# A change to a kernel

A Trainium2 kernel in raw Bass. Each change is traced through the code before it is run; then its result is given, and at the end why.

## The inputs

The reference program's inputs, by name, type and shape:

~~~text
x: float32 [3125, 128]
src: int32 [100000]
dst: int32 [100000]
edge_attr_3: float32 [100000, 3]
edge_weight: float32 [100000]
L0_gnn_W: float32 [128, 128]
L0_gnn_a_s: float32 [128]
L0_gnn_a_d: float32 [128]
L1_gnn_W_up0: float32 [32, 32]
L1_gnn_W_up1: float32 [32, 32]
L1_gnn_mlp_w0: float32 [8, 64]
L1_gnn_mlp_b0: float32 [64]
L1_gnn_mlp_w1: float32 [64, 64]
L1_gnn_mlp_b1: float32 [64]
L1_gnn_mlp_w2: float32 [64, 128]
L1_gnn_mlp_b2: float32 [128]
L1_gnn_W_out0: float32 [64, 32]
L1_gnn_W_out1: float32 [64, 32]
L2_gnn_W_l: float32 [128, 128]
L2_gnn_b_l: float32 [128]
L2_gnn_W_r: float32 [128, 128]
L2_gnn_ln_gamma: float32 [128]
L2_gnn_ln_beta: float32 [128]
L3_gnn_W1: float32 [128, 128]
L3_gnn_b1: float32 [128]
L3_gnn_W2: float32 [128, 128]
L3_gnn_b2: float32 [128]
L3_gnn_W3: float32 [128, 128]
L3_gnn_b3: float32 [128]
~~~

## The kernel

This version passes the check below. Parts that the changes do not touch are left out, as marked.

~~~python
from contextlib import ExitStack
import concourse.bass as bass
from concourse import mybir
F32 = mybir.dt.float32
F16 = mybir.dt.float16
BF16 = mybir.dt.bfloat16
I32 = mybir.dt.int32
ALU = mybir.AluOpType
ACT = mybir.ActivationFunctionType
AX = mybir.AxisListType.X
RMAX = bass.bass_isa.ReduceOp.max
P = 128
D = 128
N = 3125
NT = -(-N // P)
NP = NT * P
E = 100000
BLK = 512
CPB = BLK // P
NB = -(-E // BLK)
NC = NB * CPB
EP = NB * BLK
RP = NB // 2
NR = NT + 1
CEN = (NP + P) // 2
GT = 5
NG = NT // GT
GW = GT * P
HW = GW // 2
BANK = 512
MUL = 32
NBAS = 8
HID = 64
SEG = EP // (P // NBAS)
ZW = D + 2
SLOPE = 0.2
# ... lines 37 to 45 stand in the diff
    eng.wait_ge(sem, value)
    eng.sem_inc(carrier, 1)
class Memory:
    def __init__(self, nc, ctx, phase):
        self.nc, self.ctx, self.phase, self.numbers = nc, ctx, phase, []
    def sb(self, name, shape, dt=F32):
        return self.ctx.enter_context(self.nc.sbuf_tensor(f"{self.phase}_{name}", shape, dt))
    def ps(self, name, shape, dt=F32):
        return self.ctx.enter_context(self.nc.psum_tensor(f"{self.phase}_{name}", shape, dt))
    def sem(self, name):
        one = self.ctx.enter_context(self.nc.semaphore(f"{self.phase}_{name}"))
        self.numbers.append(one.num)
        return one
    def clear_at_exit(self):
        runs = []
        for num in sorted(self.numbers):
            if runs and runs[-1].stop == num:
                runs[-1] = range(runs[-1].start, num + 1)
            else:
                runs.append(range(num, num + 1))
        for run in runs:
            self.ctx.callback(self.nc.all_engine_barrier, sems_to_clear=run)
    def sems(self, names):
        return [self.sem(n) for n in names.split()]
class Steps:
    def __init__(self, eng, sem, carrier, base=0, per_turn=None):
        self.eng, self.sem, self.carrier, self.base, self.per_turn, self.n = eng, sem, carrier, base, per_turn, 0
    def done(self, ins):
        self.n += 1
        ins.then_inc(self.sem, 1)
    def wait(self):
        self.eng.wait_ge(self.sem, self.base + self.n)
    def wait_gated(self):
# ... lines 79 to 108 stand in the diff
        rad = sb("rad", [P, SEG])
        rad_in = sb("rad_in", [P, SEG])
        basis = sb("basis", [P, SEG])
        part = sb("part", [P, 1], I32)
        part4 = sb("part4", [P, 1], I32)
        centre = sb("centre", [P, 1])
        vec = sb("vec", [P, NC, 3])
        sq = sb("sq", [P, NC, 3])
        nrm = sb("nrm", [P, NC])
        inv = sb("inv", [P, NC])
# ... lines 119 to 134 stand in the diff
        block = ctx.enter_context(nc.Block())
        @block.sync
        def _(sp):
            sp.dma_start(w_oi[:, :], a["w0"]).then_inc(in_w, 16)
            sp.dma_start(wz[:, 0:D], a["w0T"]).then_inc(in_w, 16)
            sp.dma_start(a2[:, 0:1], a["a_s"]).then_inc(in_w, 16)
            sp.dma_start(a2[:, 1:2], a["a_d"]).then_inc(in_w, 16)
            sp.dma_start(dblk[:, :], a["dst_blk"]).then_inc(in_dst, 16)
            sp.dma_start(xT[:, :], a["xT"]).then_inc(in_x, 16)
            for k in range(NBAS):
                q = P // NBAS
                sp.dma_start(rad_in[k * q:(k + 1) * q, :], a["radius"]).then_inc(in_len, 16)
# ... lines 147 to 154 stand in the diff
            sp.dma_start(d["unit"], unit[:, :, :]).then_inc(stored, 16)
# ... lines 156 to 174 stand in the diff
            dve.wait_ge(in_dst, 16)
            dve.wait_ge(iotas, 1)
            c.done(nc.vector.tensor_copy(part_f[:, :], part[:, :]))
# ... lines 178 to 209 stand in the diff
                                            ps_z[i % 2][:, 0:(s1 - s0) * ZW])
# ... lines 211 to 244 stand in the diff
            c.done(nc.vector.tensor_tensor(sq[:, :, :], vec[:, :, :], vec[:, :, :], ALU.mult))
            c.wait()
            nc.vector.tensor_reduce(nrm[:, :], sq[:, :, :], AX, ALU.add).then_inc(sumsq, 1)
# ... lines 248 to 252 left out
            nc.vector.tensor_tensor(unit[:, :, :], vec[:, :, :],
                                    inv[:, :].rearrange("p (c o) -> p c o", o=1).to_broadcast([P, NC, 3]),
                                    ALU.mult).then_inc(unit_ready, 1)
            dve.wait_ge(exped, 1)
            nc.vector.scalar_tensor_tensor(basis[:, :], rad_in[:, :], 1.0, basis[:, :], ALU.is_le,
# ... lines 258 to 267 stand in the diff
            act.wait_ge(centre_ready, 1)
            nc.scalar.activation(rad[:, :], rad[:, :], ACT.Square, bias=centre[:, 0:1],
                                 scale=float(NBAS - 1)).then_inc(squared, 1)
            act.wait_ge(squared, 1)
            nc.scalar.activation(basis[:, :], rad[:, :], ACT.Exp, scale=-0.5).then_inc(exped, 1)
        @block.tensor
        def _(pe):
            pe.wait_ge(in_w, 64)
            nc.tensor.matmul(ps_v[:, 0:2], w_oi[:, :], a2[:, :], start=True, stop=True).then_inc(v_ready, 1)
            pe.wait_ge(wz_ready, 1)
            pe.wait_ge(in_x, 16)
            for i, (s0, s1) in enumerate(groups):
                if i >= 2:
                    pe.wait_ge(z_copied, i - 1)
                for s in range(s0, s1):
# ... lines 283 to 426 stand in the diff
        self.mv = mem.sb(f"{tag}_mv", [P, GT, 2])
        self.var = mem.sb(f"{tag}_var", [P, GT])
        self.std = mem.sb(f"{tag}_std", [P, GT])
        self.rstd = mem.sb(f"{tag}_rstd", [P, GT])
        self.var_ready, self.std_ready = mem.sem(f"{tag}_var_ready"), mem.sem(f"{tag}_std_ready")
        self.eps = eps
NORM_STEPS = 4
def norm_on_vector(nc, dve, c, nb, turn, src, dst):
    for r in range(GT):
        last = nc.vector.bn_stats(nb.stats[:, r, :], src[:, r, :])
# ... lines 437 to 439 left out
        last = nc.vector.bn_aggr(nb.mv[:, r, :], nb.stats[:, r, :])
# ... lines 441 to 447 left out
        last = nc.vector.tensor_scalar(dst[:, r, :], src[:, r, :], nb.mv[:, r, 0:1], nb.rstd[:, r:r + 1],
                                       ALU.subtract, ALU.mult)
# ... lines 450 to 453 left out
def attention(nc, a, d, keep, AT):
    with ExitStack() as ctx:
        mem = Memory(nc, ctx, "att")
        sb, ps, sem = mem.sb, mem.ps, mem.sem
# ... lines 458 to 466 left out
        up = sb("up", [P, D])
        den, rec = sb("den", [P, GT]), sb("rec", [P, GT])
        nb = NormBuffers(mem, "ln", LN_EPS)
        acc = ps("acc", [P, GT * BANK])
        px = ps("px", [P, 3 * BANK])
        acc_v = acc[:, :].rearrange("p (r c) -> p r c", c=BANK)
        carrier, chain, chain0 = mem.sems("carrier chain chain0")
        in_z, in_up, rows_c, rows_tp, rows_copied, rows_stored, in_rows, in_x = mem.sems(
            "in_z in_up rows_c rows_tp rows_copied rows_stored in_rows in_x")
        e_ready, q_done, p_ready, p_used, z_ready, up_ready, up_zero = mem.sems(
            "e_ready q_done p_ready p_used z_ready up_ready up_zero")
        acc_done, acc_free, x1_ready, x1t_ready, x1t_copied, tab_ready, tab_copied, stored = mem.sems(
            "acc_done acc_free x1_ready x1t_ready x1t_copied tab_ready tab_copied stored")
        table = d["table"].rearrange("(t p) f -> p t f", p=P)
# ... lines 481 to 483 left out
        block = ctx.enter_context(nc.Block())
# ... lines 485 to 488 left out
        def _(sp):
# ... lines 490 to 505 left out
        def _(pool):
            with pool.Fori(0, NG) as g:
                nc.gpsimd.dma_start(xg[:, :, :], x_v[:, bass.ds(g * GT, GT), :]).then_inc(in_x, 16)
                gate(pool, x1_ready, g + 1, carrier)
                nc.gpsimd.dma_start(x1_v[:, bass.ds(g * GT, GT), :], x1g[:, :, :]).then_inc(stored, 16)
                gate(pool, tab_copied, g + 1, carrier)
                nc.gpsimd.dma_start(table[:, bass.ds(g * GT, GT), :], xg[:, :, :]).then_inc(stored, 16)
                gate(pool, stored, 32 * (g + 1), carrier)
        @block.scalar
        def _(act):
            act.wait_ge(z_ready, 1)
            with act.Fori(0, NG) as g:
                gate(act, in_rows, 16 * (g + 1), carrier)
                with act.Fori(0, GT) as i:
                    for k in range(GT):
# ... lines 521 to 525 left out
                        nc.scalar.activation(e2[k % E2R][:, :], rows[:, 1, :], ACT.Exp,
                                             bias=es_low[:, bass.ds(s, 1)]).then_inc(e_ready, 1)
                norm_on_scalar(nc, act, nb, g)
        @block.vector
        def _(dve):
            c = Steps(dve, chain0, carrier)
            nc.vector.memset(up[:, :], 0.0).then_inc(up_zero, 1)
            dve.wait_ge(in_z, 16)
# ... lines 534 to 540 stand in the diff
            c.wait()
            c.done(nc.vector.tensor_scalar(ul[:, :], u[:, :], SLOPE, None, ALU.mult))
# ... lines 543 to 556 left out
            per_turn = 3 + NORM_STEPS
# ... lines 558 to 596 left out
                last = nc.tensor.transpose(px[0:NT, i * P:(i + 1) * P], row_c[:, i, :], keep["ident"][:, :])
# ... lines 598 to 617 left out
                    last = nc.tensor.transpose(px[:, r * P:(r + 1) * P], x1g[:, r, :], keep["ident"][:, :])
# ... lines 619 to 624 left out
def edge_messages(nc, a, d, keep):
    with ExitStack() as ctx:
        mem = Memory(nc, ctx, "edge")
        sb, ps, sem = mem.sb, mem.ps, mem.sem
        rng = keep["rng"]
        U = 2
        CPU = CPB // U
        iota = sb("iota", [P, NP], F16)
        src_i, dst_i, dst_c = sb("src_i", [P, NC], I32), sb("dst_i", [P, NC], I32), sb("dst_c", [P, NC])
# ... lines 634 to 636 left out
        w2 = sb("w2", [HID + 1, D])
# ... lines 638 to 648 left out
        carrier, chain, idx_copied, iotas, in_edges, in_w, in_unit, centred, scaled = mem.sems(
            "carrier chain idx_copied iotas in_edges in_w in_unit centred scaled")
        basis_in, h1p_ready, h1_ready, h2p_ready, h2_ready, w_ready = mem.sems(
            "basis_in h1p_ready h1_ready h2p_ready h2_ready w_ready")
        g_used, mid_ready, mid_used, acc_free, msg_copied, stored = mem.sems(
            "g_used mid_ready mid_used acc_free msg_copied stored")
        gathered = [[sem(f"gathered{u}{k}") for k in range(CPU)] for u in range(U)]
        mem.clear_at_exit()
        block = ctx.enter_context(nc.Block())
# ... lines 658 to 817 left out
SPLIT_STEPS = 4
def split_on_vector(nc, c, src, rest, tabs, g):
    hi, mid, lo = (t[:, bass.ds(g * GT, GT), :] for t in tabs)
# ... lines 821 to 839 left out
        mem = Memory(nc, ctx, "upd")
        sb, ps = mem.sb, mem.ps
        raw, wo = sb("raw", [P, 2, MUL]), sb("wo", [P, 2, D])
# ... lines 843 to 848 left out
        pt = ps("pt", [P, BANK])
        carrier, chain, chain0, in_w, in_msg, in_x, out_ready, x2_ready, stored, wo_ready = mem.sems(
            "carrier chain chain0 in_w in_msg in_x out_ready x2_ready stored wo_ready")
# ... lines 852 to 855 left out
        block = ctx.enter_context(nc.Block())
# ... lines 857 to 874 left out
        def _(act):
            act.wait_ge(deg_cut, 1)
            nc.scalar.activation(root[:, :], root[:, :], ACT.Sqrt).then_inc(rooted, 1)
            with act.Fori(0, NG) as g:
                norm_on_scalar(nc, act, nb, g)
# ... lines 880 to 882 left out
            c.done(nc.vector.tensor_scalar(root[:, :], keep["deg"][:, :], 1.0, None, ALU.max))
            c.wait()
            nc.vector.tensor_scalar(has[:, :], keep["deg"][:, :], 0.0, None, ALU.is_gt)
# ... lines 886 to 933 left out
        mem = Memory(nc, ctx, "sage")
        sb, ps = mem.sb, mem.ps
# ... lines 936 to 941 left out
        carrier, chain, in_w, in_x, agg_ready, agg_copied, xt_ready, xt_copied = mem.sems(
            "carrier chain in_w in_x agg_ready agg_copied xt_ready xt_copied")
        f_ready, p_free, f_sum, gelu_done, x3_ready, stored = mem.sems(
            "f_ready p_free f_sum gelu_done x3_ready stored")
        x2_v, x3_v = tiles_view(d["x2"]), tiles_view(d["x3"])
        mem.clear_at_exit()
        block = ctx.enter_context(nc.Block())
        @block.sync
        def _(sp):
            for dst, src in ((wl, "wlT"), (wr, "wrT")):
                sp.dma_start(dst[:, :], a[src]).then_inc(in_w, 16)
            for dst, src in ((bias, "bl"), (gamma, "gamma"), (beta, "beta")):
                sp.dma_start(dst[:, :], a[src].to_broadcast([P, D])).then_inc(in_w, 16)
            with sp.Fori(0, NG) as g:
                sp.dma_start(x2g[:, :, :], x2_v[:, bass.ds(g * GT, GT), :]).then_inc(in_x, 16)
                sp.wait_ge(x3_ready, g + 1)
                sp.dma_start(x3_v[:, bass.ds(g * GT, GT), :], y[:, :, :]).then_inc(stored, 16)
                gate(sp, stored, 16 * (g + 1), carrier)
        @block.scalar
        def _(act):
            with act.Fori(0, NG) as g:
                act.wait_ge(xt_ready, g + 1)
                nc.scalar.copy(flat(x2T[:, :, :]), px[:, 0:GW]).then_inc(xt_copied, 1)
                act.wait_ge(agg_ready, g + 1)
                nc.scalar.copy(flat(aggT[:, :, :]).rearrange("p (h c) -> p h c", h=2), halves(agg)
                               ).then_inc(agg_copied, 1)
                act.wait_ge(f_sum, g + 1)
                nc.scalar.activation(f[:, :, :], f[:, :, :], ACT.Gelu).then_inc(gelu_done, 1)
                norm_on_scalar(nc, act, nb1, g)
                norm_on_scalar(nc, act, nb2, g)
# ... lines 972 to 976 left out
            def over_tiles(v):
                return v[:, :].rearrange("p (o f) -> p o f", o=1).to_broadcast([P, GT, D])
# ... lines 979 to 1012 left out
                    last = nc.tensor.transpose(px[:, r * P:(r + 1) * P], x2g[:, r, :], keep["ident"][:, :])
# ... lines 1014 to 1025 left out
        mem = Memory(nc, ctx, "proj")
        sb, ps = mem.sb, mem.ps
        w = sb("w", [P, D])
        xg, xT, hg, rest = (sb(n, [P, GT, D]) for n in ("xg", "xT", "hg", "rest"))
        px, ph = ps("px", [P, 2 * BANK]), ps("ph", [P, 2 * BANK])
        carrier, chain, in_w, in_x, xt_ready, xt_copied, h_ready, h_split = mem.sems(
            "carrier chain in_w in_x xt_ready xt_copied h_ready h_split")
        x3_v = tiles_view(d["x3"])
        mem.clear_at_exit()
        block = ctx.enter_context(nc.Block())
        @block.sync
        def _(sp):
            sp.dma_start(w[:, :], a["g1"]).then_inc(in_w, 16)
            with sp.Fori(0, NG) as g:
                sp.dma_start(xg[:, :, :], x3_v[:, bass.ds(g * GT, GT), :]).then_inc(in_x, 16)
                gate(sp, xt_ready, g + 1, carrier)
        @block.scalar
        def _(act):
            with act.Fori(0, NG) as g:
                act.wait_ge(xt_ready, g + 1)
                nc.scalar.copy(flat(xT[:, :, :]), px[:, 0:GW]).then_inc(xt_copied, 1)
# ... lines 1047 to 1065 left out
                    last = nc.tensor.transpose(px[:, r * P:(r + 1) * P], xg[:, r, :], keep["ident"][:, :])
# ... lines 1067 to 1075 left out
        last = nc.vector.tensor_scalar(dst[:, r, :], src[:, r * P:(r + 1) * P],
                                       factor[:, bass.ds(g * GT + r, 1)], None, ALU.mult)
    c.done(last)
def gcn(nc, a, d, keep, layer, tabs, next_tabs, AT, out):
    final = next_tabs is None
    with ExitStack() as ctx:
        mem = Memory(nc, ctx, f"gcn{layer}")
        sb, ps = mem.sb, mem.ps
# ... lines 1084 to 1088 left out
        carrier, chain, in_w, in_row, in_x, agg_ready, agg_scaled, ht_ready, h_ready, done, out_ready, stored = mem.sems(
            "carrier chain in_w in_row in_x agg_ready agg_scaled ht_ready h_ready done out_ready stored")
        x3_v, out_v = tiles_view(d["x3"]), tiles_view(out)
        mem.clear_at_exit()
        block = ctx.enter_context(nc.Block())
# ... lines 1094 to 1108 left out
        def _(act):
            act.wait_ge(in_w, 16 if final else 32)
            with act.Fori(0, NG) as g:
                act.wait_ge(agg_scaled, g + 1)
                nc.scalar.activation(flat(hT[:, :, :]), flat(hT[:, :, :]), ACT.Identity if final else ACT.Relu,
                                     bias=b[:, 0:1]).then_inc(ht_ready, 1)
                if final:
                    norm_on_scalar(nc, act, nb, g)
        @block.vector
        def _(dve):
            per_turn = 1 + NORM_STEPS if final else 1 + SPLIT_STEPS
# ... lines 1120 to 1143 left out
        def _(pe):
            pe.wait_ge(in_w, 16 if final else 32)
            with pe.Fori(0, NG) as g:
# ... lines 1147 to 1149 left out
                for r in range(GT):
                    if final:
                        last = nc.tensor.transpose(ph[:, r * P:(r + 1) * P], hT[:, r, :], keep["ident"][:, :])
                    else:
                        last = nc.tensor.matmul(ph[:, r * P:(r + 1) * P], hT[:, r, :], w[:, :], start=True,
                                                stop=True, skip_group_check=True)
                last.then_inc(h_ready, 1)
def build(nc, a, out):
    def dram(name, shape, dt=F32):
# ... lines 1159 to 1165 stand in the diff
        "x3": dram("x3_d", (NP, D)), "dis": dram("dis_d", (1, NP)),
    }
    with ExitStack() as ctx:
        def sb(name, shape, dt=F32):
            return ctx.enter_context(nc.sbuf_tensor(name, shape, dt))
# ... lines 1171 to 1177 stand in the diff
        build_counts(nc, a, d, keep, AT)
        attention(nc, a, d, keep, AT)
# ... lines 1180 to 1189 left out
def kernel(**inputs):
# ... lines 1191 to 1202 left out
    dst = padded(v["dst"], EP, NP - 1)
    col = lambda w: w.reshape(-1, 1)
# ... lines 1205 to 1227 left out
~~~

## The check

Each version is built for the chip and then run in the instruction-level simulator with its race detector on. The run must end, and the outputs must be finite and agree with the reference within bounds. A version can fail by a data race, a semaphore race, a deadlock, NaN or inf, wrong values, a read of memory that it has not written, or a refusal by the build. The simulator fills memory that was never written with NaN and refuses most reads of bytes that still belong to an earlier tile.

## Change 1, to the kernel above

~~~diff
--- before.py
+++ after.py
@@ -37,9 +37,13 @@
 LN_EPS = 1e-5
 TINY = 1e-30
 A_BANKS = -(-NP // BANK)
-SLICE = NP // CPB
 LEAST = 3
-TGROUPS = [(0, 7), (7, 13), (13, 19), (19, 25)]
+CPG = 2
+NGRAN = NC // CPG
+GPB = CPB // CPG
+WIN = 16
+NW = NP // WIN
+RW = NT * WIN
 def bank_cols(b):
     return b * BANK, min(NP, (b + 1) * BANK)
 def gate(eng, sem, value, carrier):
@@ -79,30 +83,86 @@
         gate(self.eng, self.sem, self.base + self.n, self.carrier)
     def close(self):
         assert self.n == self.per_turn, self.n
-def load_range(eng, rng, t):
-    lo = eng.value_load(rng[0:1, bass.ds(t, 1)], min_val=0, max_val=NB - LEAST)
-    n = eng.value_load(rng[0:1, bass.ds(t + NR, 1)], min_val=LEAST, max_val=NB)
-    cum = eng.value_load(rng[0:1, bass.ds(t + 2 * NR, 1)], min_val=0, max_val=NB * NR)
+def load_range(eng, rng, t, count=NR, last=NB, least=LEAST):
+    lo = eng.value_load(rng[0:1, bass.ds(t, 1)], min_val=0, max_val=last - least)
+    n = eng.value_load(rng[0:1, bass.ds(t + count, 1)], min_val=least, max_val=last)
+    cum = eng.value_load(rng[0:1, bass.ds(t + 2 * count, 1)], min_val=0, max_val=last * count)
     return lo, n, cum
+class RangeBuffers:
+    def __init__(self, mem, tag, count, pieces, width, total, least):
+        self.count, self.pieces, self.width, self.total, self.least = count, pieces, width, total, least
+        self.low, self.high = mem.sb(f"{tag}_low", [RP, pieces]), mem.sb(f"{tag}_high", [RP, pieces])
+        self.begin, self.end = mem.sb(f"{tag}_begin", [RP, count]), mem.sb(f"{tag}_end", [RP, count])
+        self.up, self.down = mem.sb(f"{tag}_up", [RP, pieces]), mem.sb(f"{tag}_down", [RP, pieces])
+        self.act1, self.act2 = (mem.sb(f"{tag}_act{i}", [RP, count, pieces]) for i in (1, 2))
+        self.scan = [mem.sb(f"{tag}_scan{i}", [1, count]) for i in range(2)]
+        self.out = mem.sb(f"{tag}_out", [1, 3 * count])
+    def number(self, nc):
+        for t, step, n, base, mult in ((self.begin, self.width, self.count, 0, 0),
+                                       (self.end, self.width, self.count, self.width, 0),
+                                       (self.up, 1, self.pieces, 1, self.pieces),
+                                       (self.down, -1, self.pieces, self.total, -self.pieces)):
+            nc.gpsimd.iota(t[:, :], pattern=[[step, n]], base=base, channel_multiplier=mult,
+                           allow_small_or_imprecise_dtypes=True)
+    def extremes(self, nc, c, dst, ext):
+        pieces = dst[:, :].rearrange("p (b e) -> p b e", b=self.pieces)
+        nc.vector.tensor_reduce(self.low[:, :], pieces, AX, ALU.min)
+        c.done(nc.vector.tensor_reduce(self.high[:, :], pieces, AX, ALU.max))
+        c.wait()
+        shape = [RP, self.count, self.pieces]
+        def each_run(v):
+            return v[:, :].rearrange("p (o b) -> p o b", o=1).to_broadcast(shape)
+        def each_piece(v):
+            return v[:, :].rearrange("p (t o) -> p t o", o=1).to_broadcast(shape)
+        a1, a2 = self.act1[:, :, :], self.act2[:, :, :]
+        nc.vector.tensor_tensor(a1, each_run(self.low), each_piece(self.end), ALU.is_lt)
+        c.done(nc.vector.tensor_tensor(a2, each_run(self.high), each_piece(self.begin), ALU.is_ge))
+        c.wait()
+        c.done(nc.vector.tensor_tensor(a1, a1, a2, ALU.mult))
+        for i, number in enumerate((self.down, self.up)):
+            c.wait()
+            c.done(nc.vector.tensor_tensor(a2, a1, each_run(number), ALU.mult))
+            c.wait()
+            c.done(nc.vector.tensor_reduce(ext[:, i * self.count:(i + 1) * self.count], a2, AX, ALU.max))
+        c.wait()
+    def table(self, nc, c, ext, table):
+        count, total = self.count, float(self.total)
+        lo, n, cum = (self.out[:, i * count:(i + 1) * count] for i in range(3))
+        c.done(nc.vector.tensor_scalar(lo, ext[:, 0:count], -1.0, total, ALU.mult, ALU.add))
+        c.wait()
+        c.done(nc.vector.tensor_scalar(lo, lo, total - self.least, None, ALU.min))
+        c.wait()
+        c.done(nc.vector.tensor_tensor(n, ext[:, count:2 * count], lo, ALU.subtract))
+        c.wait()
+        c.done(nc.vector.tensor_scalar(n, n, float(self.least), None, ALU.max))
+        c.wait()
+        nc.vector.memset(self.scan[0][:, 0:1], 0.0)
+        c.done(nc.vector.tensor_copy(self.scan[0][:, 1:count], n[:, 0:count - 1]))
+        c.wait()
+        step, k = 1, 0
+        while step < count:
+            src, dst = self.scan[k % 2], self.scan[(k + 1) % 2]
+            nc.vector.tensor_copy(dst[:, 0:step], src[:, 0:step])
+            c.done(nc.vector.tensor_tensor(dst[:, step:count], src[:, step:count], src[:, 0:count - step], ALU.add))
+            c.wait()
+            step, k = 2 * step, k + 1
+        c.done(nc.vector.tensor_copy(cum, self.scan[k % 2][:, :]))
+        c.wait()
+        c.done(nc.vector.tensor_copy(table[:, :], self.out[:, :]))
 def prepare(nc, a, d, keep):
     with ExitStack() as ctx:
         mem = Memory(nc, ctx, "prep")
         sb, ps, sem = mem.sb, mem.ps, mem.sem
         dblk = sb("dblk", [RP, 2 * BLK], I32)
-        bmin, bmax = sb("bmin", [RP, 2]), sb("bmax", [RP, 2])
-        t_lo, t_hi = sb("t_lo", [RP, NR]), sb("t_hi", [RP, NR])
-        b_up, b_down = sb("b_up", [RP, 2]), sb("b_down", [RP, 2])
-        act1, act2 = sb("act1", [RP, NR, 2]), sb("act2", [RP, NR, 2])
-        ext = sb("ext", [RP, 2 * NR])
-        ext_all = sb("ext_all", [RP, 2 * NR])
-        scan = [sb(f"scan{i}", [1, NR]) for i in range(2)]
-        rng_f = sb("rng_f", [1, 3 * NR])
+        tiles = RangeBuffers(mem, "tiles", NR, 2, P, NB, LEAST)
+        wins = RangeBuffers(mem, "wins", NW, 2 * GPB, WIN, NGRAN, 1)
+        ext, ext_all = sb("ext", [RP, 2 * (NR + NW)]), sb("ext_all", [RP, 2 * (NR + NW)])
+        wins_i = sb("wins_i", [1, 3 * NW], I32)
+        es2, es2_all, es_inv = sb("es2", [P, 2]), sb("es2_all", [P, 2]), sb("es_inv", [P, 1])
         w_oi = sb("w_oi", [P, D])
         wz = sb("wz", [P, ZW])
         a2 = sb("a2", [P, 2])
-        vs_rep = sb("vs_rep", [P, P])
         xT = sb("xT", [P, NP])
-        es_row, es_shift = sb("es_row", [P, NP]), sb("es_shift", [P, NP])
         part_f = sb("part_f", [P, 1])
         cols = sb("cols", [P, P])
         z = sb("z", [P, NT, ZW])
@@ -119,16 +179,15 @@
         unit = sb("unit", [P, NC, 3])
         ps_v = ps("ps_v", [P, BANK])
         ps_z = [ps(f"ps_z{i}", [P, BANK]) for i in range(2)]
-        ps_e = [ps(f"ps_e{i}", [P, BANK]) for i in range(2)]
         carrier = sem("carrier")
         in_dst, in_w, in_x, in_len, in_vec = (sem(n) for n in ("in_dst", "in_w", "in_x", "in_len", "in_vec"))
         iotas, chain, extremes, reduced = (sem(n) for n in ("iotas", "chain", "extremes", "reduced"))
-        v_ready, wz_ready, z_ready, z_copied, es_ready, es_copied = (
-            sem(n) for n in ("v_ready", "wz_ready", "z_ready", "z_copied", "es_ready", "es_copied"))
+        v_ready, wz_ready, z_ready, z_copied, es_ready, es_reduced = (
+            sem(n) for n in ("v_ready", "wz_ready", "z_ready", "z_copied", "es_ready", "es_reduced"))
+        wins_ready = sem("wins_ready")
         centre_ready, clipped, squared, exped, sumsq, rooted, basis_ready, unit_ready, z_all, stored = (
             sem(n) for n in ("centre_ready", "clipped", "squared", "exped", "sumsq", "rooted", "basis_ready",
                              "unit_ready", "z_all", "stored"))
-        shifted = sem("shifted")
         ZB = 3
         groups = [(s, min(NT, s + ZB)) for s in range(0, NT, ZB)]
         mem.clear_at_exit()
@@ -147,8 +206,8 @@
             sp.dma_start(vec[:, :, :], a["vec"]).then_inc(in_vec, 16)
             sp.wait_ge(z_all, 1)
             sp.dma_start(d["z"], z[:, :, :]).then_inc(stored, 16)
-            sp.wait_ge(shifted, 1)
-            sp.dma_start(d["es_row"], es_shift[0:1, :]).then_inc(stored, 16)
+            sp.wait_ge(wins_ready, 1)
+            sp.dma_start(d["wins"], wins_i[:, :]).then_inc(stored, 16)
             sp.wait_ge(basis_ready, 1)
             sp.dma_start(d["basis_pk"], basis[:, :]).then_inc(stored, 16)
             sp.wait_ge(unit_ready, 1)
@@ -156,19 +215,15 @@
             sp.wait_ge(stored, 64)
         @block.gpsimd
         def _(pool):
-            nc.gpsimd.iota(t_lo[:, :], pattern=[[P, NR]], base=0, channel_multiplier=0,
-                           allow_small_or_imprecise_dtypes=True)
-            nc.gpsimd.iota(t_hi[:, :], pattern=[[P, NR]], base=P, channel_multiplier=0,
-                           allow_small_or_imprecise_dtypes=True)
-            nc.gpsimd.iota(b_up[:, :], pattern=[[1, 2]], base=1, channel_multiplier=2,
-                           allow_small_or_imprecise_dtypes=True)
-            nc.gpsimd.iota(b_down[:, :], pattern=[[-1, 2]], base=NB, channel_multiplier=-2,
-                           allow_small_or_imprecise_dtypes=True)
+            for r in (tiles, wins):
+                r.number(nc)
             nc.gpsimd.iota(cols[:, :], pattern=[[1, P]], base=0, channel_multiplier=0,
                            allow_small_or_imprecise_dtypes=True)
             nc.gpsimd.iota(part[:, :], pattern=[[0, 1]], base=0, channel_multiplier=1).then_inc(iotas, 1)
             pool.wait_ge(extremes, 1)
             nc.gpsimd.partition_all_reduce(ext_all[:, :], ext[:, :], RP, RMAX).then_inc(reduced, 1)
+            pool.wait_ge(es_ready, 1)
+            nc.gpsimd.partition_all_reduce(es2_all[:, :], es2[:, :], P, RMAX).then_inc(es_reduced, 1)
         @block.vector
         def _(dve):
             c = Steps(dve, chain, carrier)
@@ -178,32 +233,12 @@
             c.done(nc.vector.tensor_scalar(part4[:, :], part[:, :], 4, None, ALU.arith_shift_right))
             c.wait()
             nc.vector.tensor_scalar(centre[:, :], part4[:, :], -1.0, None, ALU.mult).then_inc(centre_ready, 1)
-            for ident in (keep["ident"], keep["ident_bf"]):
-                c.done(nc.vector.tensor_scalar(ident[:, :], cols[:, :], part_f[:, 0:1], None, ALU.is_equal))
+            c.done(nc.vector.tensor_scalar(keep["ident"][:, :], cols[:, :], part_f[:, 0:1], None, ALU.is_equal))
             dve.wait_ge(v_ready, 1)
-            c.done(nc.vector.tensor_copy(wz[:, D:ZW], ps_v[:, 0:2]))
-            c.wait()
-            nc.vector.tensor_copy(vs_rep[:, :], wz[:, D:D + 1].to_broadcast([P, P])).then_inc(wz_ready, 1)
-            dv = dblk[:, :].rearrange("p (b e) -> p b e", b=2)
-            nc.vector.tensor_reduce(bmin[:, :], dv, AX, ALU.min)
-            c.done(nc.vector.tensor_reduce(bmax[:, :], dv, AX, ALU.max))
-            c.wait()
-            def over_tiles(v):
-                return v[:, :].rearrange("p (o b) -> p o b", o=1).to_broadcast([RP, NR, 2])
-            def over_blocks(v):
-                return v[:, :].rearrange("p (t o) -> p t o", o=1).to_broadcast([RP, NR, 2])
-            nc.vector.tensor_tensor(act1[:, :, :], over_tiles(bmin), over_blocks(t_hi), ALU.is_lt)
-            c.done(nc.vector.tensor_tensor(act2[:, :, :], over_tiles(bmax), over_blocks(t_lo), ALU.is_ge))
-            c.wait()
-            c.done(nc.vector.tensor_tensor(act1[:, :, :], act1[:, :, :], act2[:, :, :], ALU.mult))
-            c.wait()
-            c.done(nc.vector.tensor_tensor(act2[:, :, :], act1[:, :, :], over_tiles(b_down), ALU.mult))
-            c.wait()
-            c.done(nc.vector.tensor_reduce(ext[:, 0:NR], act2[:, :, :], AX, ALU.max))
-            c.wait()
-            c.done(nc.vector.tensor_tensor(act2[:, :, :], act1[:, :, :], over_tiles(b_up), ALU.mult))
-            c.wait()
-            nc.vector.tensor_reduce(ext[:, NR:2 * NR], act2[:, :, :], AX, ALU.max).then_inc(extremes, 1)
+            nc.vector.tensor_copy(wz[:, D:ZW], ps_v[:, 0:2]).then_inc(wz_ready, 1)
+            tiles.extremes(nc, c, dblk, ext[:, 0:2 * NR])
+            wins.extremes(nc, c, dblk, ext[:, 2 * NR:2 * (NR + NW)])
+            dve.sem_inc(extremes, 1)
             for i, (s0, s1) in enumerate(groups):
                 dve.wait_ge(z_ready, i + 1)
                 ins = nc.vector.tensor_copy(z[:, s0:s1, :].rearrange("p t w -> p (t w)"),
@@ -211,34 +246,26 @@
                 ins.then_inc(z_copied, 1)
             dve.wait_ge(z_copied, len(groups))
             dve.sem_inc(z_all, 1)
+            nc.vector.tensor_reduce(es2[:, 0:1], z[:, :, D], AX, ALU.max)
+            c.done(nc.vector.tensor_reduce(es2[:, 1:2], z[:, :, D], AX, ALU.min))
+            c.wait()
+            nc.vector.tensor_scalar(es2[:, 1:2], es2[:, 1:2], -1.0, None, ALU.mult).then_inc(es_ready, 1)
             dve.wait_ge(reduced, 1)
-            lo, n, cum = (rng_f[:, i * NR:(i + 1) * NR] for i in range(3))
-            c.done(nc.vector.tensor_scalar(lo, ext_all[0:1, 0:NR], -1.0, float(NB), ALU.mult, ALU.add))
-            c.wait()
-            c.done(nc.vector.tensor_scalar(lo, lo, float(NB - LEAST), None, ALU.min))
-            c.wait()
-            c.done(nc.vector.tensor_tensor(n, ext_all[0:1, NR:2 * NR], lo, ALU.subtract))
-            c.wait()
-            c.done(nc.vector.tensor_scalar(n, n, float(LEAST), None, ALU.max))
-            c.wait()
-            nc.vector.memset(scan[0][:, 0:1], 0.0)
-            c.done(nc.vector.tensor_copy(scan[0][:, 1:NR], n[:, 0:NR - 1]))
-            c.wait()
-            step, k = 1, 0
-            while step < NR:
-                src, dst = scan[k % 2], scan[(k + 1) % 2]
-                nc.vector.tensor_copy(dst[:, 0:step], src[:, 0:step])
-                c.done(nc.vector.tensor_tensor(dst[:, step:NR], src[:, step:NR], src[:, 0:NR - step], ALU.add))
-                c.wait()
-                step, k = 2 * step, k + 1
-            c.done(nc.vector.tensor_copy(cum, scan[k % 2][:, :]))
-            c.wait()
-            c.done(nc.vector.tensor_copy(keep["rng"][:, :], rng_f[:, :]))
-            dve.wait_ge(es_copied, A_BANKS)
-            c.done(nc.vector.tensor_reduce(keep["es_min"][:, :], es_row[:, :], AX, ALU.min))
-            c.wait()
-            nc.vector.tensor_scalar(es_shift[:, :], es_row[:, :], keep["es_min"][:, 0:1], None,
-                                    ALU.subtract).then_inc(shifted, 1)
+            tiles.table(nc, c, ext_all[0:1, 0:2 * NR], keep["rng"])
+            wins.table(nc, c, ext_all[0:1, 2 * NR:2 * (NR + NW)], wins_i)
+            c.wait()
+            dve.sem_inc(wins_ready, 1)
+            dve.wait_ge(es_reduced, 1)
+            c.done(nc.vector.tensor_scalar(keep["es_min"][:, :], es2_all[:, 1:2], -1.0, None, ALU.mult))
+            c.done(nc.vector.tensor_scalar(keep["es_range"][:, :], es2_all[:, 0:1], es2_all[:, 1:2], TINY, ALU.add,
+                                           ALU.max))
+            c.wait()
+            c.done(nc.vector.reciprocal(es_inv[:, :], keep["es_range"][:, :]))
+            c.wait()
+            c.done(nc.vector.tensor_scalar(keep["score"][:, :], z[:, :, D], keep["es_min"][:, 0:1],
+                                           es_inv[:, 0:1], ALU.subtract, ALU.mult))
+            c.wait()
+            c.done(nc.vector.tensor_scalar(keep["score"][:, :], keep["score"][:, :], 1.0, None, ALU.min))
             dve.wait_ge(in_len, 16 * NBAS)
             nc.vector.tensor_scalar(rad[:, :], rad_in[:, :], 0.0, 1.0, ALU.max, ALU.min).then_inc(clipped, 1)
             dve.wait_ge(in_vec, 16)
@@ -258,10 +285,6 @@
                                            ALU.mult).then_inc(basis_ready, 1)
         @block.scalar
         def _(act):
-            for b in range(A_BANKS):
-                c0, c1 = bank_cols(b)
-                act.wait_ge(es_ready, b + 1)
-                nc.scalar.copy(es_row[:, c0:c1], ps_e[b % 2][:, 0:c1 - c0]).then_inc(es_copied, 1)
             act.wait_ge(sumsq, 1)
             nc.scalar.activation(nrm[:, :], nrm[:, :], ACT.Sqrt).then_inc(rooted, 1)
             act.wait_ge(clipped, 1)
@@ -283,144 +306,148 @@
                     last = nc.tensor.matmul(ps_z[i % 2][:, (s - s0) * ZW:(s - s0 + 1) * ZW],
                                             xT[:, s * P:(s + 1) * P], wz[:, :], start=True, stop=True)
                 last.then_inc(z_ready, 1)
+def build_counts(nc, a, d, keep, AT):
+    with ExitStack() as ctx:
+        mem = Memory(nc, ctx, "count")
+        sb, ps = mem.sb, mem.ps
+        rng = sb("rng", [1, 3 * NW], I32)
+        ints = sb("ints", [P, NP], I32)
+        src_i, dst_i, t1, t2 = (ints[:, i * NC:(i + 1) * NC] for i in range(4))
+        l_key, r_key = sb("l_key", [P, NC]), sb("r_key", [P, NC])
+        iota_l, iota_r = sb("iota_l", [P, P], F16), sb("iota_r", [P, RW], F16)
+        win_key = sb("win_key", [P, NW])
+        zero_l, zero_r, ones = sb("zero_l", [P, P], BF16), sb("zero_r", [P, RW], BF16), sb("ones", [P, P], BF16)
+        L = [sb(f"L{k}", [P, P], BF16) for k in range(CPG)]
+        R = [sb(f"R{k}", [P, RW], BF16) for k in range(CPG)]
+        best = sb("best", [P, NP])
+        deg_t = sb("deg_t", [NT, P])
+        deg_row = ints[0:1, :].bitcast(F32)
+        acc = [ps(f"acc{i}", [P, BANK]) for i in range(2)]
+        pd = ps("pd", [P, 2 * BANK])
+        pt = ps("pt", [P, 2 * BANK])
+        carrier, iotas, in_edges, in_rng, chain, oh_ready, oh_free, win_done, win_copied, all_copied = mem.sems(
+            "carrier iotas in_edges in_rng chain oh_ready oh_free win_done win_copied all_copied")
+        deg_ready, deg_copied, deg_stored, deg_in, deg_tp, folded, best_tp, best_used = mem.sems(
+            "deg_ready deg_copied deg_stored deg_in deg_tp folded best_tp best_used")
+        mem.clear_at_exit()
+        block = ctx.enter_context(nc.Block())
+        @block.sync
+        def _(sp):
+            sp.dma_start(src_i, a["src"]).then_inc(in_edges, 16)
+            sp.dma_start(dst_i, a["dst"]).then_inc(in_edges, 16)
+            sp.dma_start(rng[:, :], d["wins"]).then_inc(in_rng, 16)
+            sp.wait_ge(deg_copied, A_BANKS)
+            sp.dma_start(d["deg"], deg_row[:, :]).then_inc(deg_stored, 16)
+            sp.wait_ge(deg_stored, 16)
+            sp.dma_start(deg_t[:, :], d["deg"].rearrange("o (t p) -> (o t) p", p=P)).then_inc(deg_in, 16)
+        @block.gpsimd
+        def _(pool):
+            nc.gpsimd.iota(iota_l[:, :], pattern=[[1, P]], base=0, channel_multiplier=0,
+                           allow_small_or_imprecise_dtypes=True)
+            nc.gpsimd.iota(iota_r[:, :], pattern=[[1, RW]], base=0, channel_multiplier=0,
+                           allow_small_or_imprecise_dtypes=True)
+            nc.gpsimd.iota(win_key[:, :], pattern=[[P, NW]], base=0, channel_multiplier=0,
+                           allow_small_or_imprecise_dtypes=True).then_inc(iotas, 1)
+        @block.vector
+        def _(dve):
+            c = Steps(dve, chain, carrier)
+            nc.vector.memset(zero_l[:, :], 0.0)
+            nc.vector.memset(zero_r[:, :], 0.0)
+            nc.vector.memset(ones[:, :], 1.0)
+            dve.wait_ge(in_edges, 32)
+            c.done(nc.vector.tensor_scalar(t1, src_i, 7, 4, ALU.arith_shift_right,
+                                           ALU.logical_shift_left))
+            c.done(nc.vector.tensor_scalar(t2, dst_i, WIN - 1, None, ALU.bitwise_and))
+            c.wait()
+            c.done(nc.vector.tensor_tensor(r_key[:, :], t1, t2, ALU.add))
+            c.wait()
+            c.done(nc.vector.tensor_scalar(t1, dst_i, 4, 7, ALU.arith_shift_right,
+                                           ALU.logical_shift_left))
+            c.done(nc.vector.tensor_scalar(t2, src_i, P - 1, None, ALU.bitwise_and))
+            c.wait()
+            c.done(nc.vector.tensor_tensor(l_key[:, :], t1, t2, ALU.add))
+            c.wait()
+            dve.wait_ge(iotas, 1)
+            dve.sem_inc(oh_free, CPG)
+            gate(dve, in_rng, 16, carrier)
+            with dve.Fori(0, NW) as w:
+                lo, n, cum = load_range(dve, rng, w, NW, NGRAN, 1)
+                with dve.Fori(0, n) as j:
+                    for k in range(CPG):
+                        col = nc.s_assert_within((lo + j) * CPG + k, 0, NC - 1)
+                        dve.wait_ge(oh_free, (cum + j) * CPG + k + 1)
+                        nc.vector.tensor_scalar(L[k][:, :], iota_l[:, :], win_key[:, bass.ds(w, 1)],
+                                                l_key[:, bass.ds(col, 1)], ALU.add, ALU.is_equal)
+                        nc.vector.tensor_scalar(R[k][:, :], iota_r[:, :], r_key[:, bass.ds(col, 1)], None,
+                                                ALU.is_equal).then_inc(oh_ready, 1)
+            dve.wait_ge(all_copied, 1)
+            c.done(nc.vector.tensor_scalar(best[:, :], AT[:, 0, :], keep["score"][:, 0:1], None, ALU.min))
+            for s in range(1, NT):
+                c.wait()
+                c.done(nc.vector.scalar_tensor_tensor(best[:, :], AT[:, s, :], keep["score"][:, s:s + 1],
+                                                      best[:, :], ALU.min, ALU.max))
+            c.wait()
+            dve.sem_inc(folded, 1)
+            for g in range(NG):
+                dve.wait_ge(best_tp, g + 1)
+                nc.vector.tensor_reduce(keep["es_max"][:, g * GT:(g + 1) * GT],
+                                        pt[:, 0:GW].rearrange("p (t s) -> p t s", s=P), AX,
+                                        ALU.max).then_inc(best_used, 1)
+            dve.wait_ge(deg_tp, 1)
+            nc.vector.tensor_copy(keep["deg"][:, :], pd[:, 0:NT])
+        @block.scalar
+        def _(act):
+            act.sem_inc(win_copied, 2)
+            with act.Fori(0, NW // 2) as w2:
+                for i in range(2):
+                    w = w2 * 2 + i
+                    act.wait_ge(win_done, w + 1)
+                    nc.scalar.copy(AT[:, :, bass.ds(w * WIN, WIN)],
+                                   acc[i][:, 0:RW].rearrange("p (s w) -> p s w", w=WIN)).then_inc(win_copied, 1)
+            act.wait_ge(win_copied, NW + 2)
+            act.sem_inc(all_copied, 2)
+            for b in range(A_BANKS):
+                c0, c1 = bank_cols(b)
+                act.wait_ge(deg_ready, b + 1)
+                nc.scalar.copy(deg_row[:, c0:c1], pd[0:1, (b % 2) * BANK:(b % 2) * BANK + c1 - c0]
+                               ).then_inc(deg_copied, 1)
+        @block.tensor
+        def _(pe):
+            def mark(i, start):
+                return nc.tensor.matmul(acc[i][:, 0:RW], zero_l[:, :], zero_r[:, :], start=start, stop=True,
+                                        skip_group_check=True)
+            gate(pe, in_rng, 16, carrier)
+            with pe.Fori(0, NW // 2) as w2:
+                for i in range(2):
+                    w = w2 * 2 + i
+                    lo, n, cum = load_range(pe, rng, w, NW, NGRAN, 1)
+                    gate(pe, win_copied, w + 1, carrier)
+                    mark(i, True)
+                    with pe.Fori(0, n) as j:
+                        for k in range(CPG):
+                            pe.wait_ge(oh_ready, (cum + j) * CPG + k + 1)
+                            nc.tensor.matmul(acc[i][:, 0:RW], L[k][:, :], R[k][:, :], start=False, stop=True,
+                                             skip_group_check=True).then_inc(oh_free, 1)
+                    mark(i, False).then_inc(win_done, 1)
+            pe.wait_ge(all_copied, 2)
             for b in range(A_BANKS):
                 c0, c1 = bank_cols(b)
                 if b >= 2:
-                    pe.wait_ge(es_copied, b - 1)
-                nc.tensor.matmul(ps_e[b % 2][:, 0:c1 - c0], vs_rep[:, :], xT[:, c0:c1], start=True,
-                                 stop=True).then_inc(es_ready, 1)
-def build_counts(nc, a, d, keep, AT):
-    with ExitStack() as ctx:
-        mem = Memory(nc, ctx, "count")
-        sb, ps, sem = mem.sb, mem.ps, mem.sem
-        rng, es_max, deg = keep["rng"], keep["es_max"], keep["deg"]
-        es_row = sb("es_row", [P, NP])
-        iota = sb("iota", [P, NP + P], F16)
-        src_c, dst_c = sb("src_c", [P, NC]), sb("dst_c", [P, NC])
-        oh_src = [sb(f"oh_src{i}", [P, NP], BF16) for i in range(2)]
-        oh_dst = [sb(f"oh_dst{i}", [P, P], BF16) for i in range(2)]
-        A_sb = sb("A_sb", [P, NP], BF16)
-        mask = sb("mask", [P, SLICE], BF16)
-        slice_max = sb("slice_max", [P, CPB])
-        bank_sum = sb("bank_sum", [P, NT * A_BANKS])
-        ident = keep["ident_bf"]
-        A_ps = ps("A_ps", [P, A_BANKS * BANK])
-        T_ps = ps("T_ps", [P, 2 * BANK], BF16)
-        raw = oh_src[0][:, 0:2 * NC].bitcast(I32)
-        raw2 = oh_src[1][:, 0:2 * NC].bitcast(I32)
-        carrier = sem("carrier")
-        in_scores = sem("in_scores")
-        in_edges, iotas, centred, oh_ready, oh_free = (
-            sem(n) for n in ("in_edges", "iotas", "centred", "oh_ready", "oh_free"))
-        a_copied, at_ready, at_copied, scored, chain = (
-            sem(n) for n in ("a_copied", "at_ready", "at_copied", "scored", "chain"))
-        mem.clear_at_exit()
-        block = ctx.enter_context(nc.Block())
-        RING = 2
-        @block.sync
-        def _(sp):
-            sp.dma_start(es_row[:, :], d["es_row"].to_broadcast([P, NP])).then_inc(in_scores, 16)
-            sp.dma_start(raw, a["src"]).then_inc(in_edges, 16)
-            sp.dma_start(raw2, a["dst"]).then_inc(in_edges, 16)
-        @block.gpsimd
-        def _(pool):
-            nc.gpsimd.iota(iota[:, :], pattern=[[1, NP + P]], base=-CEN, channel_multiplier=0,
-                           allow_small_or_imprecise_dtypes=True).then_inc(iotas, 1)
-        def one_hot(dve, b, q, k, t):
-            c = nc.s_assert_within(b * CPB + k, 0, NC - 1)
-            dve.wait_ge(oh_free, q * CPB + k + 1)
-            nc.vector.tensor_scalar(oh_src[k % RING][:, :], iota[:, 0:NP], src_c[:, bass.ds(c, 1)], None,
-                                    ALU.is_equal)
-            nc.vector.tensor_scalar(oh_dst[k % RING][:, :], iota[:, bass.ds(t * P, P)],
-                                    dst_c[:, bass.ds(c, 1)], None, ALU.is_equal).then_inc(oh_ready, 1)
-        @block.vector
-        def _(dve):
-            dve.wait_ge(in_edges, 32)
-            nc.vector.tensor_scalar(src_c[:, :], raw, float(-CEN), None, ALU.add)
-            nc.vector.tensor_scalar(dst_c[:, :], raw2, float(-CEN), None, ALU.add).then_inc(centred, 1)
-            dve.wait_ge(centred, 1)
-            dve.wait_ge(iotas, 1)
-            dve.wait_ge(in_scores, 16)
-            dve.sem_inc(oh_free, RING)
-            lo, n, cum = load_range(dve, rng, 0)
-            for j in range(2):
-                for k in range(CPB):
-                    one_hot(dve, lo + j, cum + j, k, 0)
-            with dve.Fori(0, NT) as t:
-                lo, n, cum = load_range(dve, rng, t)
-                with dve.Fori(2, n) as j:
-                    for k in range(CPB):
-                        one_hot(dve, lo + j, cum + j, k, t)
-                lo, n, cum = load_range(dve, rng, t + 1)
-                for k in range(CPB):
-                    one_hot(dve, lo, cum, k, t + 1)
-                gate(dve, a_copied, A_BANKS * (t + 1), carrier)
-                c = Steps(dve, chain, carrier, base=t * (2 * CPB + 1), per_turn=2 * CPB + 1)
-                for k in range(CPB):
-                    one_hot(dve, lo + 1, cum + 1, k, t + 1)
-                    cols = slice(k * SLICE, (k + 1) * SLICE)
-                    c.done(nc.vector.tensor_scalar(mask[:, :], A_sb[:, cols], 1.0, None, ALU.min))
-                    c.wait_gated()
-                    c.done(nc.vector.tensor_tensor_reduce(out=mask[:, :], in0=mask[:, :], in1=es_row[:, cols],
-                                                          scale=1.0, scalar=0.0, op0=ALU.mult, op1=ALU.max,
-                                                          accum_out=slice_max[:, k:k + 1]))
-                    c.wait_gated()
-                c.done(nc.vector.tensor_reduce(es_max[:, bass.ds(t, 1)], slice_max[:, :], AX, ALU.max))
-                c.wait_gated()
-                c.close()
-                dve.sem_inc(scored, 1)
-            dve.wait_ge(a_copied, NT * A_BANKS)
-            nc.vector.tensor_reduce(deg[:, :], bank_sum[:, :].rearrange("p (t b) -> p t b", b=A_BANKS), AX, ALU.add)
-        @block.scalar
-        def _(act):
-            act.sem_inc(at_copied, 1)
-            act.sem_inc(scored, 1)
-            with act.Fori(0, NT) as t:
-                lo, n, cum = load_range(act, rng, t)
-                gate(act, oh_free, (cum + n) * CPB + RING, carrier)
-                for b in range(A_BANKS):
-                    if b == 0:
-                        gate(act, scored, t + 1, carrier)
-                    c0, c1 = bank_cols(b)
-                    nc.scalar.activation(A_sb[:, c0:c1], A_ps[:, c0:c1], ACT.Copy,
-                                         accum_out=bank_sum[:, bass.ds(t * A_BANKS + b, 1)]).then_inc(a_copied, 1)
-                for g, (s0, s1) in enumerate(TGROUPS):
-                    act.wait_ge(at_ready, t * len(TGROUPS) + g + 1)
-                    nc.scalar.copy(AT[:, s0:s1, bass.ds(t * P, P)],
-                                   T_ps[:, 0:(s1 - s0) * P].rearrange("p (s d) -> p s d", d=P)
-                                   ).then_inc(at_copied, 1)
-        @block.tensor
-        def _(pe):
-            def chunk(q, k, first=False, t_done=None):
-                pe.wait_ge(oh_ready, q * CPB + k + 1)
-                for b in range(A_BANKS):
-                    c0, c1 = bank_cols(b)
-                    if first and t_done is not None:
-                        pe.wait_ge(a_copied, t_done * A_BANKS + b + 1)
-                    last = nc.tensor.matmul(A_ps[:, c0:c1], oh_dst[k % RING][:, :], oh_src[k % RING][:, c0:c1],
-                                            start=first, stop=True, skip_group_check=True)
-                last.then_inc(oh_free, 1)
-            for j in range(2):
-                for k in range(CPB):
-                    chunk(j, k, first=(j == 0 and k == 0))
-            with pe.Fori(0, NT) as t:
-                lo, n, cum = load_range(pe, rng, t)
-                with pe.Fori(2, n) as j:
-                    for k in range(CPB):
-                        chunk(cum + j, k)
-                for k in range(CPB):
-                    chunk(cum + n, k, first=(k == 0), t_done=t)
-                    for g in ([k - 1] if k < CPB - 1 else [k - 1, k]):
-                        if g < 0:
-                            continue
-                        s0, s1 = TGROUPS[g]
-                        pe.wait_ge(at_copied, t * len(TGROUPS) + g + 1)
-                        for s in range(s0, s1):
-                            last = nc.tensor.transpose(T_ps[:, (s - s0) * P:(s - s0 + 1) * P],
-                                                       A_sb[:, s * P:(s + 1) * P], ident[:, :])
-                        last.then_inc(at_ready, 1)
-                for k in range(CPB):
-                    chunk(cum + n + 1, k)
+                    pe.wait_ge(deg_copied, b - 1)
+                for s in range(NT):
+                    last = nc.tensor.matmul(pd[:, (b % 2) * BANK:(b % 2) * BANK + c1 - c0], ones[:, :],
+                                            AT[:, s, c0:c1], start=s == 0, stop=s == NT - 1)
+                last.then_inc(deg_ready, 1)
+            pe.wait_ge(deg_in, 16)
+            nc.tensor.transpose(pd[:, 0:NT], deg_t[:, :], keep["ident"][0:NT, 0:NT]).then_inc(deg_tp, 1)
+            pe.wait_ge(folded, 1)
+            for g in range(NG):
+                if g:
+                    pe.wait_ge(best_used, g)
+                for r in range(GT):
+                    last = nc.tensor.transpose(pt[:, r * P:(r + 1) * P], best[:, (g * GT + r) * P:(g * GT + r + 1) * P],
+                                               keep["ident"][:, :])
+                last.then_inc(best_tp, 1)
 class NormBuffers:
     def __init__(self, mem, tag, eps):
         self.stats = mem.sb(f"{tag}_stats", [P, GT, 6])
@@ -534,7 +561,8 @@
             nc.vector.tensor_copy(es[:, :], z[:, :, D])
             nc.vector.tensor_scalar(es_low[:, :], z[:, :, D], SLOPE, None, ALU.mult)
             nc.vector.tensor_copy(ed[:, :], z[:, :, D + 1])
-            c.done(nc.vector.tensor_scalar(u[:, :], keep["es_max"][:, :], keep["es_min"][:, 0:1], None, ALU.add))
+            c.done(nc.vector.tensor_scalar(u[:, :], keep["es_max"][:, :], keep["es_range"][:, 0:1],
+                                           keep["es_min"][:, 0:1], ALU.mult, ALU.add))
             c.wait()
             nc.vector.memset(z[:, :, D:D + 1], 1.0)
             c.done(nc.vector.tensor_tensor(u[:, :], u[:, :], ed[:, :], ALU.add))
@@ -1159,7 +1187,7 @@
         return nc.dram_tensor(name, shape, dt, kind="Internal").ap()
     basis = dram("basis_d", (NBAS, EP))
     d = {
-        "z": dram("z_d", (P, NT, ZW)), "es_row": dram("es_row_d", (1, NP)),
+        "z": dram("z_d", (P, NT, ZW)), "deg": dram("deg_d", (1, NP)), "wins": dram("wins_d", (1, 3 * NW), I32),
         "basis": basis, "basis_pk": basis.rearrange("k (s e) -> (k s) e", e=SEG),
         "unit": dram("unit_d", (P, NC, 3)), "rows": dram("rows_d", (2, NP)), "x1": dram("x1_d", (NP, D)),
         "table": dram("table_d", (NP, D)), "msg": dram("msg_d", (P, NT, 2, P)), "x2": dram("x2_d", (NP, D)),
@@ -1171,7 +1199,8 @@
         keep = {
             "rng": sb("rng", [1, 3 * NR], I32), "es_min": sb("es_min", [P, 1]), "es_max": sb("es_max", [P, NT]),
             "deg": sb("deg", [P, NT]), "dis": sb("dis", [P, NT]), "inv_deg": sb("inv_deg", [P, NT]),
-            "ident": sb("ident", [P, P]), "ident_bf": sb("ident_bf", [P, P], BF16),
+            "ident": sb("ident", [P, P]), "score": sb("score", [P, NT]),
+            "es_range": sb("es_range", [P, 1]),
         }
         prepare(nc, a, d, keep)
         AT = sb("AT", [P, NT, NP], BF16)
~~~

### Trace

1. Hunks in order.
   - Constants: `CPG = 2`, `NGRAN = 392`, `GPB = 2`, `WIN = 16`, `NW = 200`, `RW = 400`.
   - `load_range` gains parameters. `RangeBuffers` is new (iotas, `low/high/act1/act2/scan/out`).
   - `prepare` buffers: `es_row`, `es_shift`, `vs_rep`, `ps_e` go; `ext` is widened; `wins_i`, `es2`, `es2_all`, `es_inv` come.
   - `prepare` semaphores: `es_copied`, `shifted` go; `es_reduced`, `wins_ready` come. The SP queue stores `wins`. Pool gets a second all-reduce.
   - `prepare` Vector: extremes and tables for tiles and windows, then `es_min`, `es_range`, `score`. The Scalar and Tensor `ps_e` loops go.
   - `build_counts` is rewritten: `L`, `R`, `zero_l`, `zero_r`, `ones`, `ints`, `best`; PSUM `acc0/1`, `pd`, `pt`; new semaphores.
   - `attention`: `u` uses `es_range`. `build`: DRAM `deg`, `wins`; `keep` gets `score`, `es_range` and loses `ident_bf`.

2. Range arithmetic. `dblk` is [98, 1024]. With 4 pieces each piece has 256 edges, which is two chunks of 128, matching `CPG`; 98*4 = 392 = `NGRAN`. `down` is 392 minus the index, so its maximum over active pieces gives the lowest, and `lo = 392 - ext`. An empty window has `ext = 0`, so `lo` = 392, cut to 391, and `n` = -391, raised to 1: granule 391, columns 782 and 783, inside `NC - 1`. The scan puts 0 first, then `n[0:199]`, and doubles 1, 2, ..., 128, giving an exclusive prefix sum. It closes.

3. `prepare` handshakes. Is `ext` complete when Pool reads it? `extremes(...)` ends in `c.wait()` and then `dve.sem_inc(extremes, 1)`, so yes. Are the iotas there? `dve.wait_ge(iotas, 1)` comes before, with the increment on the last Pool iota. `es2[:, 0:1]` is covered by the `c.wait()` before the negation that increments `es_ready`. `z[:, :, D]` is read after `dve.wait_ge(z_copied, len(groups))`. `wins_i` is stored after `c.wait()` and `wins_ready`. `stored` reaches 64 from four DMAs: z, wins, basis, unit. `ps_z` waits on `z_copied` are unchanged, and removing `ps_e` removed both ends of `es_ready`/`es_copied`. It closes.

4. Meaning of the scores. `score = (es - min) / range`, clipped at 1, lies in [0, 1]. `es2_all[:, 1:2]` is max(-es), so `es_min` is its negative, and the sum with the maximum is the range. The fold takes the maximum over tiles of `min(count, score)`: zero for no edge, the score for a count of at least 1. `u` becomes `es_max * es_range + es_min`, an upper value consistent with the former one. It closes.

5. One-hots. `l_key = (dst >> 4) << 7 + (src & 127)`, at most 25599, exact in fp32. `win_key` for window w is 128w, so L is 1 only for an edge of this window with that source row. `r_key = (src >> 7) << 4 + (dst & 15)`, at most 399, fits `RW`, and F16 holds 399 exactly. `acc[p, s*16 + x]` is then the count that the copy puts in `AT[:, s, 16w + x]`. It closes.

6. Space in `build_counts`. `AT` is 25*3200*2 = 160000 bytes. `ints` 12800, `best` 12800, keys 6272, `rng` 2400, `L`/`R` 2112, zeros and `ones` 1312, iotas and `win_key` 1856, `deg_t` 512: 40064. `keep` is about 1.3 KB. About 201400 bytes against the usable space of about 208 KiB. PSUM: 1+1+2+2 = 6 banks. The transposes into `pt` begin at 0, 128, 256, 384 and 512, none across a bank. It fits.

7. Ring semaphores. `dve.sem_inc(oh_free, 2)`; chunk m waits for m+1, hence m-1 completed matmuls. Chunk 2 needs 3, so chunk 0 is finished and `L[0]` free. `oh_ready` for chunk m reaches m+1 after R, with L earlier on the same Vector queue. Tensor waits the same m+1. `win_copied` starts at 2: window 2 needs 3, so window 0 was copied from `acc[0]`; window 199 needs 200. Scalar ends at 202 = `NW + 2`. No cycle is visible.

8. The first matmul in the loop is `mark(i, True)`, over `zero_l` and `zero_r`. Who writes them? Vector: `nc.vector.memset(zero_l[:, :], 0.0)` and `nc.vector.memset(zero_r[:, :], 0.0)`, neither carrying an increment. What does Tensor wait for before trip w=0, i=0? `gate(pe, in_rng, 16, carrier)`, met by the SP load of `d["wins"]`, which waits for nothing in this block; then `load_range`, which reads `rng`, written by that DMA; then `gate(pe, win_copied, 1, carrier)`, met at once by Scalar's `act.sem_inc(win_copied, 2)`. None of the three comes from Vector.

9. Could something else order them? `pe.wait_ge(oh_ready, 1)` does follow the memsets, but it comes after `mark(0, True)` in Tensor's order. For i=1 the wait has passed, since `n` is at least 1, so only the first mark is exposed. The block's start cannot order it, as the memsets are inside the same block. The Trainium skill's architecture page states that the engines run in parallel and synchronise only through semaphores. So the read of `zero_l`/`zero_r` on Tensor and the write on Vector are unordered. In time the memsets probably finish before the `in_rng` DMA lands, so values may be right, but that is timing, not order.

10. Remaining places. `ones` is read after `pe.wait_ge(all_copied, 2)`, which descends from `win_done`, then `oh_ready`, then Vector: ordered. `deg_row` overlays `src_i` and the keys' scratch; Scalar writes it after `deg_ready`, behind the same chain, so Vector's reads are finished. Bank b%2 of `pd` is reused after `deg_copied` b-1; the transpose into `pd[:, 0:25]` follows `deg_in`, which follows all seven copies. `best` is read after `folded`, incremented after `c.wait()`. `pt` is reused after `best_used`. The integer shift and mask operands are all I32 on Vector. These close.

11. Weighing. Arithmetic, space and the remaining handshakes hold. The single fault is the opening `mark(0, True)`, whose stationary and moving operands come from memsets that no wait covers. It is present on every schedule, and the race detector should report it at the first window; values and termination look sound otherwise. The forecast is a data race on `zero_l`/`zero_r`.

Verdict before the run: it fails with a data race (chance of passing: 6 in 100).

### Result

The version failed with a data race.

~~~text
RaceCondition: Single-core race (core 0)
READ(count_zero_r) without proper synchronization with prior op WRITE(count_zero_r) which is DVE instruction #91, but this READ is only synchronized with DVE instructions through #89.
Prior Instruction I-346 : DVE Memset out=[dt.uint32@count_zero_r_set:[[200, 128], [1, 200]]] mode=Const constant=0 
Current Instruction I-630 :  PE Matmult out=[dt.float32@count_acc0_set:[[512, 128], [1, 400]]] in=[dt.bfloat16@count_zero_r_set:[[400, 128], [1, 400]], dt.bfloat16@count_zero_l_set:[[128, 128], [1, 128]]] start_tensor_calc=True stop_tensor_calc=True tile_size=(128, 128) tile_position=(0, 0) 
~~~

## Trying a fix

Steps 8 and 9 found it: I-630 is `mark(0, True)` reading `zero_r` and `zero_l`, and I-346, Vector's #91, is the `zero_r` memset, beyond the #89 that Tensor is synchronised with. Tensor needs a completion count from those memsets before its loop.

~~~diff
--- before.py
+++ after.py
@@ -328,6 +328,6 @@
         carrier, iotas, in_edges, in_rng, chain, oh_ready, oh_free, win_done, win_copied, all_copied = mem.sems(
             "carrier iotas in_edges in_rng chain oh_ready oh_free win_done win_copied all_copied")
-        deg_ready, deg_copied, deg_stored, deg_in, deg_tp, folded, best_tp, best_used = mem.sems(
-            "deg_ready deg_copied deg_stored deg_in deg_tp folded best_tp best_used")
+        deg_ready, deg_copied, deg_stored, deg_in, deg_tp, folded, best_tp, best_used, zeroed = mem.sems(
+            "deg_ready deg_copied deg_stored deg_in deg_tp folded best_tp best_used zeroed")
         mem.clear_at_exit()
         block = ctx.enter_context(nc.Block())
@@ -354,5 +354,5 @@
             nc.vector.memset(zero_l[:, :], 0.0)
             nc.vector.memset(zero_r[:, :], 0.0)
-            nc.vector.memset(ones[:, :], 1.0)
+            nc.vector.memset(ones[:, :], 1.0).then_inc(zeroed, 1)
             dve.wait_ge(in_edges, 32)
             c.done(nc.vector.tensor_scalar(t1, src_i, 7, 4, ALU.arith_shift_right,
@@ -417,4 +417,5 @@
                 return nc.tensor.matmul(acc[i][:, 0:RW], zero_l[:, :], zero_r[:, :], start=start, stop=True,
                                         skip_group_check=True)
+            gate(pe, zeroed, 1, carrier)
             gate(pe, in_rng, 16, carrier)
             with pe.Fori(0, NW // 2) as w2:
~~~

The increment sits on the last of three Vector memsets, so its completion covers `zero_l`, `zero_r` and `ones` in queue order, and Tensor passes it before any `mark`. Vector's memsets wait for nothing, so no cycle arises. One semaphore is added, released with the others. The remaining risk is a later fault in the window loop, the fold or the degree path that the stop at the first mark hid; steps 7 and 10 found none. Chance of passing: 77 in 100.

The patched version passed the check.

The pass confirms that one Vector count passed before `mark(0, True)` removes the race, and that no second fault stops the check; the patched version was not run on a chip. The patch cures the fault: the count follows both zero fills in Vector's queue. Since it sits on the memset of `ones`, the first mark also waits for a tile it does not read, and Tensor can no longer start before the memsets end. No other printed place needs mending.

## Why change 1 failed

The deciding rule is the Trainium skill's, on its architecture page: engines run in parallel and synchronise only through semaphores, so unsynchronised access to the same memory is a real hazard.

Before the change no such operands existed. Tensor's first matmul in `build_counts` stood in `chunk`, behind `pe.wait_ge(oh_ready, q * CPB + k + 1)`, and read one-hots that the awaited count covers. The added mark runs ahead of that wait.

On a chip, stale operands would put garbage into window 0, but the range DMA's roughly 2 µs fixed cost may hide it; not run.

The trace in hindsight. Steps 8 and 9 decided it, and both hold: they listed what Tensor passes before the first mark and showed that none of it comes from Vector. The recount agrees with the trace: 392 granules, 200 windows, 40064 bytes for the buffers, `win_copied` ending at 202. The message confirms `zero_r`; it names `zero_l` only as the matmul's other operand, so the race on `zero_l` rests on the code. The patched version adds only the order that was missing, so its pass settles the doubts of steps 2 to 7 and 10 for the check: ranges, handshakes, one-hots, space, ring counts and bank reuse. The remark in step 9 that the memsets probably finish first was not tested.

To carry over. When a rewrite adds constant operands filled by one engine inside a block, list every wait the consuming engine passes before its first use and check that one descends from the fill; a wait later in the same loop does not cover the first trip.
